# A change to a kernel

A Trainium2 kernel in raw Bass. Each change is traced through the code before it is run; then its result is given, and at the end why.

## The inputs

From the reference program:

~~~python
kernel_name = 'mk_adj_resnorm_d2_adj_r2_e33d61'
~~~

The reference program's inputs, by name, type and shape:

~~~text
x: float32 [1354, 256]
adj: int32 [1354, 1354]
L0_gnn_weight: float32 [256, 256]
L1_gnn_in_W: float32 [256, 256]
L1_gnn_in_b: float32 [256]
L1_gnn_out_W: float32 [256, 256]
L1_gnn_out_b: float32 [256]
L1_gnn_r_W: float32 [256, 768]
L1_gnn_r_b: float32 [256]
L1_gnn_z_W: float32 [256, 768]
L1_gnn_z_b: float32 [256]
L1_gnn_h_W: float32 [256, 768]
L1_gnn_h_b: float32 [256]
L1_gnn_o1_W: float32 [256, 256]
L1_gnn_o1_b: float32 [256]
L1_gnn_o2_W: float32 [256, 256]
L1_gnn_o2_b: float32 [256]
~~~

## The kernel

This version passes the check below. Parts that the changes do not touch are left out, as marked.

~~~python
from contextlib import ExitStack
import concourse.bass as bass
from concourse import mybir
ALU = mybir.AluOpType
ACT = mybir.ActivationFunctionType
AX_X = mybir.AxisListType.X
AX_XY = mybir.AxisListType.XY
F32 = mybir.dt.float32
F16 = mybir.dt.float16
I32 = mybir.dt.int32
P = 128
STEPS = 5
EPS = 1e-5
LO = 2048.0
# ... lines 15 to 17 left out
def gated_graph_net(nc: bass.Bass, x, adj, w0, in_W, in_b, out_W, out_b, r_W, r_b, z_W, z_b,
                    h_W, h_b, o1_W, o1_b, o2_W, o2_b, out):
    N, D = x.shape
    NC = -(-N // P)
    NF = N // P
    H = D // P
    TW = 512
    TILES = [(a, min(TW, N - a)) for a in range(0, N, TW)]
    NT = len(TILES)
    CPT = TW // P
    KC = 3 * H
    M6 = 3 * H
    G = M6 * P
    assert H == 2 and NT == 3 and r_W.shape == (D, 3 * D)
    def rows(c):
        return min(P, N - c * P)
    def chunks(t):
        return range(t * CPT, min((t + 1) * CPT, NC))
    def column_runs(t):
        c0, c1 = chunks(t)[0], chunks(t)[-1] + 1
        return [(P, c0, min(c1, NF))] + ([(rows(NF), NF, c1)] if c1 > NF else [])
    with ExitStack() as ctx:
        def sb(name, shape, dt=F32):
            return ctx.enter_context(nc.sbuf_tensor(name, shape, dt))
        def sem(name):
            return ctx.enter_context(nc.semaphore(name))
        A = sb("A", [P, NC, N], F16)
        AT = sb("AT", [P, NC, N], F16)
        X = sb("X", [P, NC, D])
        SnH = sb("SnH", [P, NC, D], F16)
        SnL = sb("SnL", [P, NC, D], F16)
        Sm = sb("Sm", [P, H, N])
        Wh = sb("Wh", [P, KC, G], F16)
        Wl = sb("Wl", [P, KC, G], F16)
        Wp = sb("Wp", [P, KC, G], F16)
        Oh = sb("Oh", [P, 2 * H, D], F16)
        Ol = sb("Ol", [P, 2 * H, D], F16)
        Op = sb("Op", [P, 2 * H, D], F16)
        ident = sb("ident", [P, P])
        ident16 = sb("ident16", [P, P], F16)
        b_gate = sb("b_gate", [P, M6])
        b_o1 = sb("b_o1", [P, H])
        b_o2 = sb("b_o2", [P, D])
        v_gate = sb("v_gate", [P, 2, M6])
        rdeg = sb("rdeg", [P, NC])
        cdeg = sb("cdeg", [P, NC])
        cdeg_parts = sb("cdeg_parts", [P, NC, NC])
        norm = sb("norm", [P, NC])
# ... lines 66 to 81 stand in the diff
        act_mem = sb("act_mem", [P, 4 * H * TW])
        gR, gZ, gH = (act_mem[:, q * H * TW:(q + 1) * H * TW].rearrange("p (k n) -> p k n", k=H)
                      for q in range(3))
        rs_mem = act_mem[:, 3 * H * TW:4 * H * TW].bitcast(F16).rearrange("p (s k n) -> p s k n", s=2, k=H)
        rsH, rsL = rs_mem[:, 0], rs_mem[:, 1]
        relu = act_mem[:, 0:NC * D].rearrange("p (c d) -> p c d", c=NC)
        XHL = act_mem[:, 0:NC * D].bitcast(F16).rearrange("p (s c d) -> p s c d", s=2, c=NC)
        gt_mem = sb("gt_mem", [P, 4 * G])
        gT = gt_mem[:, :].rearrange("p (k g) -> p k g", k=4)
        XB = gt_mem[:, 0:NC * D].rearrange("p (c d) -> p c d", c=NC)
        sf_mem = sb("sf_mem", [P, 2 * N])
# ... lines 93 to 100 stand in the diff
        io_W = act_mem[:, NC * D:NC * D + 4 * D].rearrange("p (w k m) -> p w k m", w=2, k=H)
        o_W = Dc[:, 0:4 * D].rearrange("p (w k m) -> p w k m", w=2, k=H)
        deg_rows = nc.dram_tensor("deg_rows", [2, N], F32).ap()
        ps = ctx.enter_context(nc.psum_tensor("ps", [P, 8, TW], F32))
        def ps16(b):
            return ps[:, b, :].bitcast(F16)
# ... lines 107 to 112 left out
        bias_in = sem("bias_in")
# ... lines 114 to 123 left out
        w_scale = sem("w_scale")
        v_sum = sem("v_sum")
        v_ready = sem("v_ready")
        x_hi = sem("x_hi")
        x_lo = sem("x_lo")
        at_psA = sem("at_psA")
        at_psB = sem("at_psB")
        at_sbA = sem("at_sbA")
        at_sbB = sem("at_sbB")
# ... lines 133 to 140 stand in the diff
        norm_ready = sem("norm_ready")
# ... lines 142 to 149 stand in the diff
        mv_ready = sem("mv_ready")
        clip_ready = sem("clip_ready")
        norm_root = sem("norm_root")
        std_ready = sem("std_ready")
        rstd_ready = sem("rstd_ready")
        x1_ready = sem("x1_ready")
        job_ps = sem("job_ps")
        w_hi = sem("w_hi")
        w_lo = sem("w_lo")
        w_p = sem("w_p")
        sm_ready = sem("sm_ready")
        deg_out = sem("deg_out")
        deg_in = sem("deg_in")
# ... lines 163 to 169 left out
        gate_pre = [sem(f"{g}_pre") for g in "rzh"]
# ... lines 171 to 175 left out
        s_hi = sem("s_hi")
        s_lo = sem("s_lo")
        tn_ps = sem("tn_ps")
        tn_hi = sem("tn_hi")
# ... lines 180 to 186 stand in the diff
        y2_ready = sem("y2_ready")
        st2_ready = sem("st2_ready")
        mv2_ready = sem("mv2_ready")
        std2_ready = sem("std2_ready")
        rstd2_ready = sem("rstd2_ready")
        out_ready = sem("out_ready")
# ... lines 193 to 200 stand in the diff
            g = [i for i, (a, b) in enumerate(XG) if a <= c < b][0]
            return g + 1 + (XG[g][1] > NF)
        def x_runs(g):
            a, b = XG[g]
            return [(P, a, min(b, NF))] + ([(rows(NF), NF, b)] if b > NF else [])
        def split_count(job):
            return 2 + [j for j in JOBS if j[0] != "state"].index(job) + 1
# ... lines 208 to 212 left out
        def _(sp):
            for g, (a, b) in enumerate(XG):
                full = min(b, NF)
                sp.dma_start(X[:, a:full, :], x[a * P:full * P, :].rearrange("(c p) d -> p c d", p=P)) \
                  .then_inc(x_in[g], 16)
                if full < b:
                    sp.dma_start(X[0:rows(full), full, :], x[full * P:N, :]).then_inc(x_in[g], 16)
# ... lines 220 to 236 left out
            sp.dma_start(Dr[:, :], deg_rows[0:1, :].to_broadcast([P, N])).then_inc(deg_in, 16)
            sp.wait_ge(job_ps, JOBS.index(("outw", 0)) + 1)
            sp.dma_start(Dc[:, :], deg_rows[1:2, :].to_broadcast([P, N])).then_inc(deg_in, 16)
            writes = 0
            for t in range(NT):
                a, b = chunks(t)[0], chunks(t)[-1] + 1
                full = min(b, NF)
                sp.wait_ge(out_ready, b)
# ... lines 245 to 247 left out
                if full < b:
                    sp.dma_start(out[full * P:N, :], XB[0:rows(full), full, :]).then_inc(out_written, 16)
# ... lines 250 to 252 left out
        def _(pool):
# ... lines 254 to 257 left out
            def load_rows(c):
                pool.dma_start(A[0:rows(c), c, :], adj[c * P:c * P + rows(c), :]).then_inc(adj_in[c], 16)
# ... lines 260 to 269 left out
            def lowered(n, w, hi):
                pool.wait_ge(w_hi, n)
                nc.gpsimd.tensor_scalar(w, hi, 1.0 / LO, None, ALU.mult).then_inc(w_p, 1)
# ... lines 273 to 282 left out
            pool.wait_ge(job_ps, len(JOBS))
            pool.wait_ge(bias_in, 16 * 7)
            for c in range(NC):
                r = rows(c)
                pool.wait_ge(x1_ready, c + 1)
# ... lines 288 to 290 left out
        def _(pe):
            mm = nc.tensor.matmul
            def adj_transposes(j):
                rj = rows(j)
                pe.wait_ge(adj_in[j], 16)
                if j >= 1:
# ... lines 297 to 300 left out
                    elif 4 <= kc < KC:
                        pe.wait_ge(w_lo, kc - 3)
# ... lines 303 to 344 left out
            for t in range(NT):
                row_products(NC - 1, [(0, t), (1, t)]).then_inc(sum_done, 1)
            pe.wait_ge(w0_in, 16)
            pe.wait_ge(at_sbA, NC)
# ... lines 349 to 360 stand in the diff
                    ins = mm(ps[0:r, L0_BANK[c], 0:D], Sm[:, k, c * P:c * P + r], w0_sb[:, k, :],
                             start=(k == 0), stop=(k == H - 1))
                ins.then_inc(l0_done, 1)
            pe.wait_ge(io_in, 16 * 4)
            pe.wait_ge(gate_T, 4)
            for j, (kind, k) in enumerate(JOBS):
                b = PAIRS[j % 4]
                if j < 4:
                    pe.wait_ge(relu_ready, L0_READ[j])
# ... lines 370 to 376 stand in the diff
                        for m in range(H):
                            ins = mm(ps[:, b + hf, 0:G // 2], io_W[:, w, m, kh * P:(kh + 1) * P],
                                     gT[:, w * H + m, hf * G // 2:(hf + 1) * G // 2],
                                     start=(m == 0), stop=(m == H - 1))
                elif kind == "outw":
                    for w in range(2):
                        for kk in range(H):
                            for m in range(H):
                                ins = nc.tensor.transpose(
                                    ps[:, b + w, kk * D + m * P:kk * D + (m + 1) * P],
                                    o_W[:, w, m, kk * P:(kk + 1) * P], ident[:, :])
                else:
                    for c in chunks(k):
                        r = rows(c)
                        pe.wait_ge(x1_ready, c + 1)
                        for hf in range(H):
# ... lines 393 to 400 stand in the diff
                    adjacency = AT if g < H else A
                    f = (g % H) * P
                    if drained is not None and g % H == 0:
                        pe.wait_ge(uv_hi, drained + g // H)
                        pe.wait_ge(uv_lo, drained + g // H)
                    for k in ks:
                        r = rows(k)
                        for part in (SnH, SnL):
                            ins = mm(ps[:, AGG + g, 0:n], part[0:r, k, f:f + P], adjacency[0:r, k, a:a + n],
                                     start=(first and k == ks[0] and part is SnH),
                                     stop=(last and k == ks[-1] and part is SnL))
                    if last and g % H == H - 1:
                        ins.then_inc(agg_done, 1)
            def gate_products(t, q, m, kcs, first, last):
                a, n = TILES[t]
                col = (q * H + m) * P
                for kc in kcs:
# ... lines 418 to 423 left out
                    for w, v in ((Wh, hi), (Wl, hi), (Wp, lo)):
                        ins = mm(ps[:, BANK[t][q] + m, 0:n], w[:, kc, col:col + P], v,
                                 start=(first and kc == kcs[0] and w is Wh),
                                 stop=(last and kc == kcs[-1] and w is Wp))
                return ins
            def state_transposes(t, hi_ready, lo_ready):
                for i, (part, ready) in enumerate(((SfH, hi_ready), (SfL, lo_ready))):
                    pe.wait_ge(*ready)
                    for c in chunks(t):
                        r = rows(c)
                        for hf in range(H):
                            at = (c % CPT) * D + hf * P
# ... lines 436 to 471 stand in the diff
                neighbours(2, range(NC), True, True, 6 * st + 3)
                pe.wait_ge(uv_hi, 6 * st + 5)
                pe.wait_ge(uv_lo, 6 * st + 5)
                state_transposes(0, (s_hi, NT * st + 4), (s_lo, NT * st + 4))
                gates(1, st)
                pe.wait_ge(tn_hi, 4 * st + 5)
# ... lines 478 to 484 stand in the diff
                a, n = TILES[t]
                for m in range(H):
                    for kk in range(H):
                        for w, v in ((Oh, SfH), (Ol, SfH), (Op, SfL)):
                            ins = mm(ps[:, O1_BANK[t] + m, 0:n], w[:, kk, m * P:(m + 1) * P],
                                     v[:, kk, a:a + n], start=(kk == 0 and w is Oh),
                                     stop=(kk == H - 1 and w is Op))
                ins.then_inc(o1_done, 1)
            def out2(t):
                pe.wait_ge(t_hi, t + 1)
                pe.wait_ge(t_lo, t + 1)
                for c in chunks(t):
# ... lines 497 to 505 stand in the diff
            out1(0)
            out1(1)
            pe.wait_ge(s_hi, NT * STEPS + 3)
            pe.wait_ge(s_lo, NT * STEPS + 3)
            out1(2)
            out2(0)
            pe.wait_ge(tanh_ready, 4)
# ... lines 513 to 515 left out
        def _(act):
            def copy(o, i, scale=1.0):
                return nc.scalar.activation(o, i, ACT.Copy, scale=scale)
            with nc.allow_non_contiguous_dma(reason="biases become columns, once"):
                for q, b in enumerate((r_b, z_b, h_b)):
                    act.dma_start(b_gate[:, q * H:(q + 1) * H], b.rearrange("(k p) -> p k", p=P)) \
                       .then_inc(bias_in, 16)
                act.dma_start(b_o1[:, :], o1_b.rearrange("(k p) -> p k", p=P)).then_inc(bias_in, 16)
            for i, b in enumerate((in_b, out_b)):
                act.dma_start(b_in[:, i, :], b.rearrange("(a d) -> a d", a=1).to_broadcast([P, D])) \
                   .then_inc(bias_in, 16)
            act.dma_start(b_o2[:, :], o2_b.rearrange("(a d) -> a d", a=1).to_broadcast([P, D])).then_inc(bias_in, 16)
            def x_high(g):
                for r, a, b in x_runs(g):
                    copy(XHL[0:r, 0, a:b, :], X[0:r, a:b, :], xscale[0:r, 0:1]).then_inc(x_hi, 1)
# ... lines 531 to 542 left out
            def gate_sixth(kc):
                act.wait_ge(gate_ps, kc + 1)
                both = ps[:, 6:8, 0:G // 2]
                if kc < 4:
                    copy(gT[:, kc, :].rearrange("p (a g) -> p a g", a=2), both).then_inc(gate_T, 1)
                else:
                    if kc == 4:
                        act.wait_ge(w_scale, 4)
                    copy(Wh[:, kc, :].rearrange("p (a g) -> p a g", a=2), both, wscale[:, 0:1]).then_inc(w_hi, 1)
# ... lines 552 to 558 left out
            for j in range(NC):
                if j >= AHEAD:
                    half_transposed(j)
# ... lines 562 to 573 stand in the diff
                    nc.scalar.activation(rstd[0:r, c0:c1], newton[0:r, 0, c0:c1], ACT.Sqrt).then_inc(done, 1)
            act.wait_ge(norm_ready, 1)
            for c in range(NC):
                r = rows(c)
# ... lines 578 to 605 stand in the diff
                    act.wait_ge(agg_done, 6 * st + 2 * t + s + 1)
                    copy(UVH[:, s * H:(s + 1) * H, a:a + n], ps[:, AGG + s * H:AGG + (s + 1) * H, 0:n], 1 / LO) \
                        .then_inc(uv_hi, 1)
            def gate(t, st, q, buf, func):
                a, n = TILES[t]
                for m in range(H):
                    act.wait_ge(gate_pre[q], 2 * NT * st + 2 * t + m + 1)
                    nc.scalar.activation(buf[:, m, 0:n], buf[:, m, 0:n], func, scale=wscale[:, 1:2],
                                         bias=b_gate[:, q * H + m:q * H + m + 1]).then_inc(gate_act[q], 1)
            def gates(t, st, before_h=None):
                a, n = TILES[t]
                gate(t, st, 0, gR, ACT.Sigmoid)
                act.wait_ge(rs_m, NT * st + t + 1)
                copy(rsH[:, :, 0:n], gR[:, :, 0:n], 1 / LO).then_inc(rs_hi, 1)
                gate(t, st, 1, gZ, ACT.Sigmoid)
                if before_h:
                    before_h()
                gate(t, st, 2, gH, ACT.Tanh)
                act.wait_ge(upd, 3 * NT * st + 3 * t + 3)
                copy(SfH[:, :, a:a + n], Sm[:, :, a:a + n], 1 / LO).then_inc(s_hi, 1)
            def state_nodes(t, count):
                act.wait_ge(tn_ps, count)
                c0, full = chunks(t)[0], min(chunks(t)[-1] + 1, NF)
                nf = full - c0
                copy(SnH[:, c0:full, :], ps16(TBANK[t])[:, 0:nf * D].rearrange("p (c d) -> p c d", c=nf), LO) \
                    .then_inc(tn_hi, 1)
                if full <= chunks(t)[-1]:
                    r = rows(full)
# ... lines 634 to 639 stand in the diff
                neighbours_hi(2, st)
                state_nodes(0, 6 * st + 3)
                gates(1, st)
                gates(2, st, lambda: state_nodes(1, 6 * st + 5))
            for t in range(NT):
                a, n = TILES[t]
                act.wait_ge(o1_done, t + 1)
# ... lines 647 to 656 stand in the diff
                return nc.vector.scalar_tensor_tensor(out=o, in0=hi, scalar=-LO, in1=full,
                                                      op0=ALU.mult, op1=ALU.add)
            dve.wait_ge(id_ready, 1)
            nc.vector.tensor_copy(ident16[:, :], ident[:, :]).then_inc(id16_ready, 1)
            def scales(out2, src, done):
                tmp = out2[:, 1:2]
                nc.vector.tensor_scalar(tmp.bitcast(I32), src.bitcast(I32), EXPONENT, None, ALU.bitwise_and) \
                    .then_inc(done, 1)
                dve.wait_ge(done, 1)
                nc.vector.tensor_scalar(tmp, tmp, LEAST, 1 / TOP, ALU.max, ALU.mult).then_inc(done, 1)
                dve.wait_ge(done, 2)
                nc.vector.reciprocal(out2[:, 0:1], tmp).then_inc(done, 2)
            nc.vector.memset(AT[:, NF, :], 0.0).then_inc(at_zero, 1)
            nc.vector.memset(peak[:, :], 0.0).then_inc(x_peak, 1)
            dve.wait_ge(x_peak, 1)
            for g, (c0, c1) in enumerate(XG):
                dve.wait_ge(x_in[g], 16 * (1 + (c1 > NF)))
                full = min(c1, NF)
# ... lines 675 to 680 left out
            def half_transposed(j):
# ... lines 682 to 684 left out
                nc.vector.tensor_copy(AT[:, 6:NF, j * P:j * P + rj], four[:, :, 0:rj]).then_inc(at_sbB, 1)
                if j == 0:
                    dve.wait_ge(at_zero, 1)
                nc.vector.tensor_copy(AT[0:rl, NF, j * P:j * P + rj],
                                      ps16(7)[0:rl, (NF - 6) * P:(NF - 6) * P + rj]).then_inc(at_sbB, 1)
# ... lines 690 to 694 left out
            def x_low(g):
                dve.wait_ge(x_hi, x_parts(XG[g][0]))
                for r, a, b in x_runs(g):
                    nc.vector.scalar_tensor_tensor(out=XHL[0:r, 1, a:b, :], in0=X[0:r, a:b, :],
                                                   scalar=xscale[0:r, 0:1], in1=XHL[0:r, 0, a:b, :],
                                                   op0=ALU.mult, op1=ALU.subtract).then_inc(x_lo, 1)
# ... lines 701 to 714 left out
            def other_peaks():
                dve.wait_ge(io_in, 16 * 4)
                for i, pair in enumerate((io_W, o_W)):
                    nc.vector.tensor_reduce(peak[:, 8 + i:9 + i], pair.rearrange("p w k m -> p (w k m)"), AX_X,
                                            ALU.max, apply_absolute_value=True).then_inc(w_peak, 1)
            def weight_scale():
# ... lines 721 to 723 left out
                nc.vector.scalar_tensor_tensor(out=peak_all[:, 8:9], in0=peak_all[:, 8:9], scalar=float(D),
                                               in1=peak_all[:, 5:6], op0=ALU.mult, op1=ALU.mult).then_inc(w_max, 1)
                dve.wait_ge(w_max, 2)
# ... lines 727 to 737 stand in the diff
                    nc.vector.tensor_tensor_reduce(junk[:, :], gates_raw[:, m, w * D:(w + 1) * D], b_in[:, w, :],
                                                   wscale[:, 0:1], 0.0, ALU.mult, ALU.add, v_gate[:, w, m:m + 1]) \
                        .then_inc(v_ready, 1)
# ... lines 741 to 744 left out
            for j in range(AHEAD, NC):
                half_transposed(j)
                if j - GATES_FROM in (4, 5):
                    kc = j - GATES_FROM
                    dve.wait_ge(w_hi, kc - 3)
                    nc.vector.scalar_tensor_tensor(
                        out=Wl[:, kc, :].rearrange("p (a g) -> p a g", a=2), in0=ps[:, 6:8, 0:G // 2],
                        scalar=wscale[:, 0:1], in1=Wh[:, kc, :].rearrange("p (a g) -> p a g", a=2),
                        op0=ALU.mult, op1=ALU.subtract).then_inc(w_lo, 1)
# ... lines 754 to 757 left out
            def exact_roots(y, v, r, c0, c1):
# ... lines 759 to 764 left out
                link(nc.vector.tensor_tensor(w, y, y, ALU.mult))
                link(nc.vector.scalar_tensor_tensor(out=w, in0=w, scalar=-0.5, in1=v, op0=ALU.mult, op1=ALU.mult))
                return nc.vector.scalar_tensor_tensor(out=y, in0=w, scalar=1.5, in1=y, op0=ALU.add, op1=ALU.mult)
            dve.wait_ge(cdeg_part, NC)
            nc.vector.tensor_reduce(cdeg[:, :], cdeg_parts[:, :, :], AX_X, ALU.add).then_inc(cdeg_ready, 1)
            dve.wait_ge(cdeg_ready, 1)
            nc.vector.tensor_scalar(newton[:, 0, :], cdeg[:, :], 1.0, None, ALU.max).then_inc(clip_ready, 1)
            dve.wait_ge(norm_root, 1)
# ... lines 773 to 786 stand in the diff
                for c in cs:
                    dve.wait_ge(s_stat, c + 1)
                    nc.vector.bn_aggr(mv[0:rows(c), c, :], stats[0:rows(c), c, :]).then_inc(s_mv, 1)
                for r, c0, c1 in column_runs(t):
                    dve.wait_ge(s_mv, c1)
                    nc.vector.tensor_scalar(newton[0:r, 0, c0:c1], mv[0:r, c0:c1, 1], EPS, None, ALU.add) \
                        .then_inc(s_var, 1)
# ... lines 794 to 811 stand in the diff
                    o, hi, full = (Ol[:, :, :].rearrange("p a d -> p (a d)"), Oh[:, :, :].rearrange("p a d -> p (a d)"),
# ... lines 813 to 837 stand in the diff
                    dve.wait_ge(uv_hi, 6 * st + 2 * t + s + 1)
                    low(UVL[:, s * H:(s + 1) * H, a:a + n], UVH[:, s * H:(s + 1) * H, a:a + n],
                        ps[:, AGG + s * H:AGG + (s + 1) * H, 0:n]).then_inc(uv_lo, 1)
            def gate(t, st, q, buf):
                a, n = TILES[t]
                dve.wait_ge(gate_done[q], NT * st + t + 1)
                for m in range(H):
                    nc.vector.scalar_tensor_tensor(
                        out=buf[:, m, 0:n], in0=Dr[:, a:a + n], scalar=v_gate[:, 0, q * H + m:q * H + m + 1],
                        in1=ps[:, BANK[t][q] + m, 0:n], op0=ALU.mult, op1=ALU.add).then_inc(gate_sum, 1)
                for m in range(H):
                    dve.wait_ge(gate_sum, 6 * NT * st + 6 * t + 2 * q + m + 1)
                    nc.vector.scalar_tensor_tensor(
                        out=buf[:, m, 0:n], in0=Dc[:, a:a + n], scalar=v_gate[:, 1, q * H + m:q * H + m + 1],
                        in1=buf[:, m, 0:n], op0=ALU.mult, op1=ALU.add).then_inc(gate_pre[q], 1)
            def gates(t, st, before_h=None):
                a, n = TILES[t]
                gate(t, st, 0, gR)
                dve.wait_ge(gate_act[0], 2 * NT * st + 2 * t + 2)
                nc.vector.tensor_tensor(gR[:, :, 0:n], gR[:, :, 0:n], Sm[:, :, a:a + n], ALU.mult) \
                    .then_inc(rs_m, 1)
                dve.wait_ge(rs_hi, NT * st + t + 1)
                low(rsL[:, :, 0:n], rsH[:, :, 0:n], gR[:, :, 0:n]).then_inc(rs_lo, 1)
                gate(t, st, 1, gZ)
                if before_h:
                    before_h()
                gate(t, st, 2, gH)
                dve.wait_ge(gate_act[2], 2 * NT * st + 2 * t + 2)
                nc.vector.scalar_tensor_tensor(out=gH[:, :, 0:n], in0=gH[:, :, 0:n], scalar=LO,
                                               in1=Sm[:, :, a:a + n], op0=ALU.mult,
                                               op1=ALU.subtract).then_inc(upd, 1)
                dve.wait_ge(gate_act[1], 2 * NT * st + 2 * t + 2)
                dve.wait_ge(upd, 3 * NT * st + 3 * t + 1)
                nc.vector.tensor_tensor(gH[:, :, 0:n], gH[:, :, 0:n], gZ[:, :, 0:n], ALU.mult).then_inc(upd, 1)
                dve.wait_ge(upd, 3 * NT * st + 3 * t + 2)
                nc.vector.tensor_tensor(Sm[:, :, a:a + n], Sm[:, :, a:a + n], gH[:, :, 0:n], ALU.add) \
                    .then_inc(upd, 1)
                dve.wait_ge(s_hi, NT * st + 3 + t + 1)
                low(SfL[:, :, a:a + n], SfH[:, :, a:a + n], Sm[:, :, a:a + n]).then_inc(s_lo, 1)
            def state_nodes(t, count):
                dve.wait_ge(tn_ps, count)
                c0, full = chunks(t)[0], min(chunks(t)[-1] + 1, NF)
                nf = full - c0
                b = ps16(TBANK[t] + 1)
                nc.vector.tensor_copy(SnL[:, c0:full, :], b[:, 0:nf * D].rearrange("p (c d) -> p c d", c=nf)) \
                    .then_inc(tn_lo, 1)
# ... lines 884 to 895 stand in the diff
                gates(1, st)
# ... lines 897 to 907 stand in the diff
                    bank, at = (2, 0, 4)[t] + (c % CPT) // 2, (c % 2) * D
# ... lines 909 to 919 stand in the diff
                last_norm(t)
_INS = ['x', 'adj', 'L0_gnn_weight', 'L1_gnn_in_W', 'L1_gnn_in_b', 'L1_gnn_out_W', 'L1_gnn_out_b',
        'L1_gnn_r_W', 'L1_gnn_r_b', 'L1_gnn_z_W', 'L1_gnn_z_b', 'L1_gnn_h_W', 'L1_gnn_h_b',
        'L1_gnn_o1_W', 'L1_gnn_o1_b', 'L1_gnn_o2_W', 'L1_gnn_o2_b']
def kernel(**inputs):
# ... lines 925 to 930 left out
    for name in _INS:
        a = _np.ascontiguousarray(inputs[name])
        arrays[f"in_{name}_dram"] = a
        args.append(nc.dram_tensor(f"in_{name}_dram", a.shape, _mybir.dt.from_np(a.dtype),
                                   kind="ExternalInput").ap())
# ... lines 936 to 940 left out
~~~

## The check

Each version is built for the chip and then run in the instruction-level simulator with its race detector on. The run must end, and the outputs must be finite and agree with the reference within bounds. A version can fail by a data race, a semaphore race, a deadlock, NaN or inf, wrong values, a read of memory that it has not written, or a refusal by the build. The simulator fills memory that was never written with NaN and refuses most reads of bytes that still belong to an earlier tile.

## Change 1, to the kernel above

~~~diff
--- before.py
+++ after.py
@@ -66,16 +66,18 @@
         stats = sb("stats", [P, NC, 6])
         mv = sb("mv", [P, NC, 2])
         rstd = sb("rstd", [P, NC])
+        shift = sb("shift", [P, NC])
         newton = sb("newton", [P, 2, NC])
         peak = sb("peak", [P, 10])
         peak_all = sb("peak_all", [P, 10])
         junk = sb("junk", [P, D])
         xscale = sb("xscale", [P, 2])
-        wscale = sb("wscale", [P, 2])
+        wscale = sb("wscale", [P, 3])
         uv = sb("uv", [P, 4 * N])
         UVH = uv[:, 0:2 * N].bitcast(F16).rearrange("p (k n) -> p k n", k=2 * H)
         UVL = uv[:, 2 * N:4 * N].bitcast(F16).rearrange("p (k n) -> p k n", k=2 * H)
         gates_raw = uv[:, 0:3 * H * 3 * D].rearrange("p (k m) -> p k m", k=3 * H)
+        b_in = uv[:, 9 * H * D:9 * H * D + 2 * D].rearrange("p (w d) -> p w d", w=2)
         Tm = uv[:, 0:2 * N].rearrange("p (k n) -> p k n", k=H)
         TH = uv[:, 2 * N:3 * N].bitcast(F16).rearrange("p (k n) -> p k n", k=H)
         TL = uv[:, 3 * N:4 * N].bitcast(F16).rearrange("p (k n) -> p k n", k=H)
@@ -93,8 +95,6 @@
         SfH = sf_mem[:, 0:N].bitcast(F16).rearrange("p (k n) -> p k n", k=H)
         SfL = sf_mem[:, N:2 * N].bitcast(F16).rearrange("p (k n) -> p k n", k=H)
         w0_sb = sf_mem[:, 0:2 * D].rearrange("p (k m) -> p k m", k=H)
-        b_in = SnL[:, :, :].rearrange("p c d -> p (c d)")[:, 0:4 * D].bitcast(F32) \
-            .rearrange("p (w d) -> p w d", w=2)
         Dr = sb("Dr", [P, N])
         Dc = sb("Dc", [P, N])
         row_copy = Dr[:, 0:N // 2].bitcast(F16)
@@ -133,8 +133,7 @@
         gate_ps = sem("gate_ps")
         gate_T = sem("gate_T")
         sum_done = sem("sum_done")
-        sum_act = sem("sum_act")
-        sum_dve = sem("sum_dve")
+        sum_read = sem("sum_read")
         l0_done = sem("l0_done")
         rdeg_ready = sem("rdeg_ready")
         cdeg_ready = sem("cdeg_ready")
@@ -142,8 +141,8 @@
         relu_ready = sem("relu_ready")
         res_ready = sem("res_ready")
         stat_ready = sem("stat_ready")
-        agg_ready = sem("agg_ready")
-        agg2_ready = sem("agg2_ready")
+        mv_part = sem("mv_part")
+        mv2_part = sem("mv2_part")
         norm_exact = sem("norm_exact")
         x_peak_part = sem("x_peak_part")
         w_max = sem("w_max")
@@ -180,7 +179,7 @@
         tn_lo = sem("tn_lo")
         o1_done = sem("o1_done")
         tanh_ready = sem("tanh_ready")
-        tm_ready = sem("tm_ready")
+        shift_ready = sem("shift_ready")
         t_hi = sem("t_hi")
         t_lo = sem("t_lo")
         o2_done = sem("o2_done")
@@ -193,8 +192,8 @@
         out_written = sem("out_written")
         AHEAD, GATES_FROM = 3, 4
         L0_BANK = [(6 + c) % 8 for c in range(NC)]
-        JOBS = [("outw", 0), ("fuse", 0), ("state", 0), ("fuse", 1), ("state", 1), ("fuse", 2),
-                ("state", 2), ("fuse", 3)]
+        JOBS = [("outw", 0), ("fuse", 0), ("fuse", 1), ("state", 0), ("fuse", 2), ("state", 1),
+                ("fuse", 3), ("state", 2)]
         PAIRS = [2, 4, 6, 0]
         L0_READ = [6, 8, 10, NC]
         def x_parts(c):
@@ -349,12 +348,10 @@
             pe.wait_ge(at_sbB, 2 * NC)
             for c in range(NC):
                 r = rows(c)
-                if c == 0:
-                    pe.wait_ge(sum_act, 1)
-                elif c == CPT:
-                    pe.wait_ge(sum_dve, 1)
-                elif c == 6:
-                    pe.wait_ge(sum_act, 2)
+                if c % CPT == 0:
+                    pe.wait_ge(sum_read, c // CPT + 1)
+                elif c == 4 + 2:
+                    pe.wait_ge(sum_read, 3)
                 elif c >= 8:
                     pe.wait_ge(relu_ready, c - 7)
                 for k in range(H):
@@ -370,7 +367,7 @@
                 elif JOBS[j - 4][0] != "state":
                     pe.wait_ge(w_lo, split_count(JOBS[j - 4]))
                 else:
-                    pe.wait_ge(sm_ready, JOBS[j - 4][1] + 1)
+                    pe.wait_ge(s_hi, JOBS[j - 4][1] + 1)
                 if kind == "fuse":
                     w, kh = divmod(k, H)
                     for hf in range(2):
@@ -393,8 +390,8 @@
                             ins = nc.tensor.transpose(ps[:, b + hf, (c % CPT) * P:(c % CPT) * P + r],
                                                       X[0:r, c, hf * P:(hf + 1) * P], ident[0:r, 0:r])
                 ins.then_inc(job_ps, 1)
-            pe.wait_ge(w_lo, split_count(JOBS[-1]))
-            pe.wait_ge(sm_ready, NT)
+            pe.wait_ge(s_hi, 2)
+            pe.wait_ge(w_lo, split_count(("fuse", 3)))
             def neighbours(t, ks, first, last, drained=None):
                 a, n = TILES[t]
                 for g in range(2 * H):
@@ -436,36 +433,40 @@
                             ins = nc.tensor.transpose(ps16(TBANK[t] + i)[0:r, at:at + P],
                                                       part[:, hf, c * P:c * P + r], ident16[:, :])
                     ins.then_inc(tn_ps, 1)
-            def gates(t, st, between=None):
+            def gates(t, st):
                 for q in range(2):
                     for m in range(H):
                         ins = gate_products(t, q, m, range(KC), True, True)
                     ins.then_inc(gate_done[q], 1)
-                if between:
-                    between()
                 if t < 2:
                     pe.wait_ge(gate_pre[0], 2 * NT * st + 2 * t + 2)
                 else:
                     pe.wait_ge(gate_pre[1], 2 * NT * st + 2 * t)
                 for m in range(H):
                     gate_products(t, 2, m, range(2 * H), True, False)
+                if t == 2:
+                    state_transposes(1, (s_hi, NT * st + 5), (s_lo, NT * st + 5))
+                    pe.wait_ge(gate_pre[1], 2 * NT * st + 2 * t + 2)
                 pe.wait_ge(rs_hi, NT * st + t + 1)
                 pe.wait_ge(rs_lo, NT * st + t + 1)
                 for m in range(H):
                     ins = gate_products(t, 2, m, range(2 * H, KC), False, True)
                 ins.then_inc(gate_done[2], 1)
             with pe.Fori(0, STEPS) as st:
+                pe.wait_ge(tn_hi, 4 * st + 1)
+                pe.wait_ge(tn_lo, 4 * st + 1)
+                neighbours(0, range(0, CPT), True, False)
                 pe.wait_ge(tn_hi, 4 * st + 2)
                 pe.wait_ge(tn_lo, 4 * st + 2)
-                neighbours(0, range(0, 2 * CPT - 2), True, False)
+                neighbours(0, range(CPT, 2 * CPT - 2), False, False)
                 state_transposes(2, (s_hi, NT * st + 3), (s_lo, NT * st + 3))
                 neighbours(0, range(2 * CPT - 2, 2 * CPT), False, False)
                 pe.wait_ge(tn_hi, 4 * st + 4)
                 pe.wait_ge(tn_lo, 4 * st + 4)
                 neighbours(0, range(2 * CPT, NC), False, True)
                 neighbours(1, range(NC), True, True, 6 * st + 1)
-                pe.wait_ge(w_p, split_count(JOBS[-1]))
-                pe.wait_ge(w_lo, split_count(JOBS[-1]))
+                pe.wait_ge(w_p, split_count(("fuse", 3)))
+                pe.wait_ge(w_lo, split_count(("fuse", 3)))
                 pe.wait_ge(uv_hi, 6 * st + 2)
                 pe.wait_ge(uv_lo, 6 * st + 2)
                 gates(0, st)
@@ -478,7 +479,7 @@
                 pe.wait_ge(tn_lo, 4 * st + 5)
                 pe.wait_ge(uv_hi, 6 * st + 6)
                 pe.wait_ge(uv_lo, 6 * st + 6)
-                gates(2, st, lambda: state_transposes(1, (s_hi, NT * st + 5), (s_lo, NT * st + 5)))
+                gates(2, st)
             O1_BANK = (0, 4, 6)
             O2_BANK = (2, 0, 4)
             def out1(t):
@@ -497,9 +498,9 @@
                     r = rows(c)
                     bank, at = O2_BANK[t] + (c % CPT) // 2, (c % 2) * D
                     for kk in range(H):
-                        for v, w in ((TH, Oh), (TH, Ol), (TL, Op)):
+                        for v, w in ((TH, Oh), (TH, Ol), (TL, Oh)):
                             ins = mm(ps[0:r, bank, at:at + D], v[:, kk, c * P:c * P + r], w[:, H + kk, :],
-                                     start=(kk == 0 and w is Oh), stop=(kk == H - 1 and w is Op))
+                                     start=(kk == 0 and w is Oh and v is TH), stop=(kk == H - 1 and v is TL))
                     ins.then_inc(o2_done, 1)
             pe.wait_ge(tn_hi, 4 * STEPS + 2)
             pe.wait_ge(tn_lo, 4 * STEPS + 2)
@@ -562,12 +563,12 @@
                 if 0 <= j - GATES_FROM < KC:
                     gate_sixth(j - GATES_FROM)
                 row_sums(j)
+            for t in range(NT):
+                a, n = TILES[t]
+                act.wait_ge(sum_done, t + 1)
+                copy(Sm[:, :, a:a + n], ps[:, 2 * t:2 * t + 2, 0:n]).then_inc(sum_read, 1)
             act.wait_ge(clip_ready, 1)
             nc.scalar.activation(norm[:, :], newton[:, 0, :], ACT.Sqrt).then_inc(norm_root, 1)
-            for t in (0, 2):
-                a, n = TILES[t]
-                act.wait_ge(sum_done, t + 1)
-                copy(Sm[:, :, a:a + n], ps[:, 2 * t:2 * t + 2, 0:n]).then_inc(sum_act, 1)
             def roots(t, mv_done, done):
                 for r, c0, c1 in column_runs(t):
                     act.wait_ge(mv_done, t + 1 + (c1 > NF))
@@ -578,28 +579,40 @@
                 act.wait_ge(l0_done, c + 1)
                 nc.scalar.activation(relu[0:r, c, :], ps[0:r, L0_BANK[c], 0:D],
                                      ACT.Relu, scale=norm[0:r, c:c + 1]).then_inc(relu_ready, 1)
-                if c == 2 * CPT - 1:
-                    roots(0, mv_ready, std_ready)
-            for j, (kind, k) in enumerate(JOBS):
+            def weights_high(kind, k):
+                j = JOBS.index((kind, k))
                 b = PAIRS[j % 4]
-                if kind == "state":
-                    a, n = TILES[k]
-                    if k < 2:
-                        roots(k + 1, mv_ready, std_ready)
-                        cs = chunks(k)
-                        act.wait_ge(x1_ready, cs[-1] + 1)
-                        copy(SnH[:, cs[0]:cs[-1] + 1, :], X[:, cs[0]:cs[-1] + 1, :], LO).then_inc(tn_hi, 1)
-                    act.wait_ge(job_ps, j + 1)
-                    copy(SfH[:, :, a:a + n], ps[:, b:b + 2, 0:n]).then_inc(s_hi, 1)
-                    copy(Sm[:, :, a:a + n], ps[:, b:b + 2, 0:n], LO).then_inc(sm_ready, 1)
-                elif kind == "fuse":
-                    act.wait_ge(job_ps, j + 1)
-                    copy(Wh[:, k, :].rearrange("p (a g) -> p a g", a=2), ps[:, b:b + 2, 0:G // 2],
-                         wscale[:, 0:1]).then_inc(w_hi, 1)
+                act.wait_ge(job_ps, j + 1)
+                if kind == "fuse":
+                    o, full = Wh[:, k, :].rearrange("p (a g) -> p a g", a=2), ps[:, b:b + 2, 0:G // 2]
                 else:
-                    act.wait_ge(job_ps, j + 1)
-                    copy(Oh[:, :, :].rearrange("p a d -> p (a d)"),
-                         ps[:, b:b + 2, :].rearrange("p a n -> p (a n)"), wscale[:, 0:1]).then_inc(w_hi, 1)
+                    o, full = (Oh[:, :, :].rearrange("p a d -> p (a d)"),
+                               ps[:, b:b + 2, :].rearrange("p a n -> p (a n)"))
+                copy(o, full, wscale[:, 0:1]).then_inc(w_hi, 1)
+            def first_nodes(t):
+                cs = chunks(t)
+                act.wait_ge(x1_ready, cs[-1] + 1)
+                copy(SnH[:, cs[0]:cs[-1] + 1, :], X[:, cs[0]:cs[-1] + 1, :], LO).then_inc(tn_hi, 1)
+            def first_features(t):
+                j = JOBS.index(("state", t))
+                b = PAIRS[j % 4]
+                a, n = TILES[t]
+                act.wait_ge(job_ps, j + 1)
+                copy(Sm[:, :, a:a + n], ps[:, b:b + 2, 0:n], LO).then_inc(sm_ready, 1)
+                copy(SfH[:, :, a:a + n], ps[:, b:b + 2, 0:n]).then_inc(s_hi, 1)
+            weights_high("outw", 0)
+            roots(0, mv_ready, std_ready)
+            weights_high("fuse", 0)
+            first_nodes(0)
+            weights_high("fuse", 1)
+            first_features(0)
+            roots(1, mv_ready, std_ready)
+            weights_high("fuse", 2)
+            first_nodes(1)
+            first_features(1)
+            roots(2, mv_ready, std_ready)
+            weights_high("fuse", 3)
+            first_features(2)
             def neighbours_hi(t, st):
                 a, n = TILES[t]
                 for s in range(2):
@@ -634,6 +647,7 @@
                     copy(SnH[0:r, full, :], ps16(TBANK[t])[0:r, nf * D:(nf + 1) * D], LO).then_inc(tn_hi, 1)
             with act.Fori(0, STEPS) as st:
                 state_nodes(2, 6 * st + 1)
+                act.wait_ge(v_ready, 2 * M6)
                 neighbours_hi(0, st)
                 neighbours_hi(1, st)
                 gates(0, st)
@@ -647,10 +661,15 @@
                 for m in range(H):
                     nc.scalar.activation(Tm[:, m, a:a + n], ps[:, (0, 4, 6)[t] + m, 0:n], ACT.Tanh,
                                          scale=wscale[:, 1:2], bias=b_o1[:, m:m + 1]).then_inc(tanh_ready, 1)
-                act.wait_ge(tm_ready, t + 1)
-                copy(TH[:, :, a:a + n], Tm[:, :, a:a + n], 1 / LO).then_inc(t_hi, 1)
+                act.wait_ge(tanh_ready, 2 * t + 2)
+                copy(TH[:, :, a:a + n], Tm[:, :, a:a + n], LO).then_inc(t_hi, 1)
             for t in range(NT):
                 roots(t, mv2_ready, std2_ready)
+                for c in chunks(t):
+                    r = rows(c)
+                    act.wait_ge(shift_ready, t + 1 + (c >= NF))
+                    nc.scalar.activation(XB[0:r, c, :], XB[0:r, c, :], ACT.Identity, scale=rstd[0:r, c:c + 1],
+                                         bias=shift[0:r, c:c + 1]).then_inc(out_ready, 1)
         @block.vector
         def _(dve):
             def low(o, hi, full):
@@ -727,11 +746,11 @@
                 nc.vector.tensor_reduce(peak_all[:, 4:5], peak_all[:, 5:10], AX_X, ALU.max).then_inc(w_max, 1)
                 dve.wait_ge(w_max, 3)
                 scales(wscale, peak_all[:, 4:5], w_scale)
-            def bias_vectors(i):
-                if i == 0:
-                    dve.wait_ge(bias_in, 16 * 7)
-                    dve.wait_ge(w_scale, 4)
-                for n in range(4 * i, 4 * i + 4):
+                nc.vector.tensor_scalar(wscale[:, 2:3], wscale[:, 1:2], 1.0 / LO, None, ALU.mult).then_inc(w_scale, 1)
+            def bias_vectors():
+                dve.wait_ge(bias_in, 16 * 7)
+                dve.wait_ge(w_scale, 5)
+                for n in range(2 * M6):
                     w, m = divmod(n, M6)
                     if n:
                         dve.wait_ge(v_ready, n)
@@ -773,14 +792,8 @@
             exact_roots(norm, newton, P, 0, NC).then_inc(norm_exact, 1)
             dve.wait_ge(norm_exact, 1)
             nc.vector.tensor_scalar(norm[:, :], norm[:, :], xscale[:, 1:2], None, ALU.mult).then_inc(norm_ready, 1)
-            bias_vectors(0)
-            dve.wait_ge(sum_done, 2)
-            a, n = TILES[1]
-            nc.vector.tensor_copy(Sm[:, :, a:a + n], ps[:, 2:4, 0:n]).then_inc(sum_dve, 1)
-            bias_vectors(1)
-            bias_vectors(2)
-            def layer_norm(t, src, dst, sems):
-                s_stat, s_mv, s_var, s_std, s_rstd, s_out = sems
+            def moments(t, src, sems):
+                s_stat, s_mv, s_var, s_std, s_rstd = sems
                 cs = chunks(t)
                 for c in cs:
                     nc.vector.bn_stats(stats[0:rows(c), c, :], src[0:rows(c), c, :]).then_inc(s_stat, 1)
@@ -794,18 +807,18 @@
                 for r, c0, c1 in column_runs(t):
                     dve.wait_ge(s_std, t + 1 + (c1 > NF))
                     exact_roots(rstd, newton, r, c0, c1).then_inc(s_rstd, 1)
-                for c in cs:
-                    r = rows(c)
-                    dve.wait_ge(s_rstd, t + 1 + (c >= NF))
-                    nc.vector.tensor_scalar(dst[0:r, c, :], src[0:r, c, :], mv[0:r, c, 0:1], rstd[0:r, c:c + 1],
-                                            ALU.subtract, ALU.mult).then_inc(s_out, 1)
             def first_norm(t):
                 dve.wait_ge(res_ready, chunks(t)[-1] + 1)
-                layer_norm(t, X, X, (stat_ready, agg_ready, mv_ready, std_ready, rstd_ready, x1_ready))
-            def fused_low(j, k):
-                b = PAIRS[j % 4]
-                dve.wait_ge(w_hi, split_count(JOBS[j]))
-                if JOBS[j][0] == "fuse":
+                moments(t, X, (stat_ready, mv_part, mv_ready, std_ready, rstd_ready))
+                for c in chunks(t):
+                    r = rows(c)
+                    dve.wait_ge(rstd_ready, t + 1 + (c >= NF))
+                    nc.vector.tensor_scalar(X[0:r, c, :], X[0:r, c, :], mv[0:r, c, 0:1], rstd[0:r, c:c + 1],
+                                            ALU.subtract, ALU.mult).then_inc(x1_ready, 1)
+            def weights_low(kind, k):
+                b = PAIRS[JOBS.index((kind, k)) % 4]
+                dve.wait_ge(w_hi, split_count((kind, k)))
+                if kind == "fuse":
                     o, hi, full = (Wl[:, k, :].rearrange("p (a g) -> p a g", a=2),
                                    Wh[:, k, :].rearrange("p (a g) -> p a g", a=2), ps[:, b:b + 2, 0:G // 2])
                 else:
@@ -813,25 +826,30 @@
                                    ps[:, b:b + 2, :].rearrange("p a n -> p (a n)"))
                 nc.vector.scalar_tensor_tensor(out=o, in0=full, scalar=wscale[:, 0:1], in1=hi,
                                                op0=ALU.mult, op1=ALU.subtract).then_inc(w_lo, 1)
-            def first_state(t):
-                a, n = TILES[t]
-                if t < 2:
-                    dve.wait_ge(tn_hi, t + 1)
-                    c0, c1 = chunks(t)[0], chunks(t)[-1] + 1
-                    nc.vector.scalar_tensor_tensor(
-                        out=SnL[:, c0:c1, :], in0=X[:, c0:c1, :], scalar=LO, in1=SnH[:, c0:c1, :],
-                        op0=ALU.mult, op1=ALU.subtract).then_inc(tn_lo, 1)
-                dve.wait_ge(sm_ready, t + 1)
+            def first_nodes(t):
+                dve.wait_ge(tn_hi, t + 1)
+                c0, c1 = chunks(t)[0], chunks(t)[-1] + 1
+                nc.vector.scalar_tensor_tensor(
+                    out=SnL[:, c0:c1, :], in0=X[:, c0:c1, :], scalar=LO, in1=SnH[:, c0:c1, :],
+                    op0=ALU.mult, op1=ALU.subtract).then_inc(tn_lo, 1)
+            def first_features(t):
+                a, n = TILES[t]
                 dve.wait_ge(s_hi, t + 1)
                 low(SfL[:, :, a:a + n], SfH[:, :, a:a + n], Sm[:, :, a:a + n]).then_inc(s_lo, 1)
             first_norm(0)
-            for j, (kind, k) in enumerate(JOBS):
-                if kind == "state":
-                    if k < 2:
-                        first_norm(k + 1)
-                    first_state(k)
-                else:
-                    fused_low(j, k)
+            weights_low("outw", 0)
+            weights_low("fuse", 0)
+            first_nodes(0)
+            weights_low("fuse", 1)
+            first_norm(1)
+            first_features(0)
+            first_nodes(1)
+            weights_low("fuse", 2)
+            first_norm(2)
+            first_features(1)
+            weights_low("fuse", 3)
+            first_features(2)
+            bias_vectors()
             def neighbours_lo(t, st):
                 a, n = TILES[t]
                 for s in range(2):
@@ -884,12 +902,12 @@
                 if full <= chunks(t)[-1]:
                     r = rows(full)
                     nc.vector.tensor_copy(SnL[0:r, full, :], b[0:r, nf * D:(nf + 1) * D]).then_inc(tn_lo, 1)
-            dve.wait_ge(deg_in, 32)
-            dve.wait_ge(v_ready, 2 * M6)
             with dve.Fori(0, STEPS) as st:
                 state_nodes(2, 6 * st + 2)
                 neighbours_lo(0, st)
                 neighbours_lo(1, st)
+                dve.wait_ge(deg_in, 32)
+                dve.wait_ge(v_ready, 2 * M6)
                 gates(0, st)
                 neighbours_lo(2, st)
                 state_nodes(0, 6 * st + 4)
@@ -897,11 +915,10 @@
                 gates(2, st, lambda: state_nodes(1, 6 * st + 6))
             def split_tanh(t):
                 a, n = TILES[t]
-                dve.wait_ge(tanh_ready, 2 * t + 2)
-                nc.vector.tensor_scalar(Tm[:, :, a:a + n], Tm[:, :, a:a + n], LO, None, ALU.mult) \
-                    .then_inc(tm_ready, 1)
                 dve.wait_ge(t_hi, t + 1)
-                low(TL[:, :, a:a + n], TH[:, :, a:a + n], Tm[:, :, a:a + n]).then_inc(t_lo, 1)
+                nc.vector.scalar_tensor_tensor(out=TL[:, :, a:a + n], in0=Tm[:, :, a:a + n], scalar=LO,
+                                               in1=TH[:, :, a:a + n], op0=ALU.mult, op1=ALU.subtract) \
+                    .then_inc(t_lo, 1)
             def last_norm(t):
                 for c in chunks(t):
                     r = rows(c)
@@ -909,11 +926,16 @@
                     dve.wait_ge(o2_done, min(c // 2 * 2 + 2, NC))
                     dve.wait_ge(xb_ready, c + 1)
                     nc.vector.scalar_tensor_tensor(out=XB[0:r, c, :], in0=ps[0:r, bank, at:at + D],
-                                                   scalar=wscale[0:r, 1:2],
+                                                   scalar=wscale[0:r, 2:3],
                                                    in1=XB[0:r, c, :], op0=ALU.mult, op1=ALU.add) \
                         .then_inc(y2_ready, 1)
                 dve.wait_ge(y2_ready, chunks(t)[-1] + 1)
-                layer_norm(t, XB, XB, (st2_ready, agg2_ready, mv2_ready, std2_ready, rstd2_ready, out_ready))
+                moments(t, XB, (st2_ready, mv2_part, mv2_ready, std2_ready, rstd2_ready))
+                for r, c0, c1 in column_runs(t):
+                    dve.wait_ge(rstd2_ready, t + 1 + (c1 > NF))
+                    nc.vector.scalar_tensor_tensor(out=shift[0:r, c0:c1], in0=mv[0:r, c0:c1, 0], scalar=-1.0,
+                                                   in1=rstd[0:r, c0:c1], op0=ALU.mult, op1=ALU.mult) \
+                        .then_inc(shift_ready, 1)
             for t in range(NT):
                 split_tanh(t)
             for t in range(NT):
~~~

### Trace

1. Diff inventory, in order.
 - Storage: new `shift`; `wscale` grows to 3 columns; `b_in` moves from `SnL` to the tail of `uv`.
 - Semaphores: `sum_act`/`sum_dve` become `sum_read`; `agg_ready`/`agg2_ready` become `mv_part`/`mv2_part`; `tm_ready` goes; `shift_ready` comes.
 - `JOBS` is reordered, which moves the bank pairs.
 - PE layer-0 loop: the bank and `Sm` waits are rewritten.
 - PE jobs: reuse after a state job now waits `s_hi`; the closing waits are `s_hi` 2 and `w_lo` of fuse 3.
 - PE `gates`: `between` becomes an inline `state_transposes(1)`. The step start waits `tn_hi` 1, then 2.
 - PE `out2`: `Op` becomes `Oh` on `TL`.
 - ACT: all three sum copies come first; jobs are unrolled; `v_ready` wait; `TH` scaled by `LO`; final normalisation with Identity.
 - DVE: `wscale[:, 2:3]`, `bias_vectors` moved, `layer_norm` split, jobs unrolled, step-start waits moved, `TL` and `shift` computed.

2. Sizes. `AT[:, 6:NF]` is filled from a view named `four`, and `L0_READ = [6, 8, 10, NC]`, so NF = 10 and NC = 11 fit. Independently, `NT == 3` with TW = 512 gives N > 1024, hence NC ≥ 9. CPT = 4, H = 2, D = 256.

3. Does `b_in` fit in `uv`? `gates_raw` ends at 3·2·768 = 4608, equal to 9·H·D. `b_in` ends at 5120. With NF = 10 and NC = 11, N ≥ 1281 and 4N ≥ 5124. It fits without touching `gates_raw`. Later overwriters are `UVH` (ACT, after `act.wait_ge(v_ready, 2 * M6)`) and `UVL` (DVE, after a `uv_hi` wait that follows it). Both come after the bias reads, so the new home is ordered.

4. `wscale[:, 2:3]`: `scales` increments 1, 1, 2, reaching 4; the new op makes 5. Can a wait for 4 pass on the new op alone? 2 + 1 = 3, so the reciprocal is still required. The new op reads column 1, finished under `dve.wait_ge(done, 2)`. `bias_vectors` waits 5, ahead of the later DVE use in `last_norm`.

5. Layer-0 loop, by hand. `L0_BANK = [(6 + c) % 8 ...]`: c = 0..7 use banks 6, 7, 0, 1, 2, 3, 4, 5; c = 8, 9, 10 use 6, 7, 0. The sum of tile t sits in banks 2t, 2t+1, and ACT copies them in order with `.then_inc(sum_read, 1)`.
 - c = 0: `c % CPT == 0`, waits `sum_read` 1. `Sm` tile 0 is written, and banks 0 and 1 are free for c = 2, 3.
 - c = 4: waits `sum_read` 2. `Sm` tile 1 is written and banks 2, 3 are free.
 - c = 6: waits 3. Banks 4, 5 are free.
 - c = 8: 8 % 4 = 0, so the first branch is taken again and waits `sum_read` 3, already passed at c = 6. The branch `elif c >= 8: pe.wait_ge(relu_ready, c - 7)` is not reached.
 - c = 9 waits `relu_ready` 2; c = 10 waits 3.

6. Does c = 8 need that lost wait? It writes `ps[0:r, 6, 0:D]`, the bank that holds chunk 0's product. ACT reads it with `nc.scalar.activation(relu[0:r, c, :], ps[0:r, L0_BANK[c], 0:D], ...)` at c = 0, incrementing `relu_ready`. The old chain tested `c == 0`, `c == CPT`, `c == 6`, so c = 8 fell through to `relu_ready` 1. Now it does not.

7. Does another line order PE's c = 8 after ACT's c = 0 read? Between c = 1 and c = 8 PE waits only on `sum_read`. ACT issues all three sum copies before `act.wait_ge(clip_ready, 1)`, the norm root, `act.wait_ge(norm_ready, 1)` and the first Relu. So `sum_read` 3 precedes the read and says nothing about it. The `l0_done` wait is in the other direction. Nothing orders the pair: a matmul with `start` into bank 6 against a ScalarE read of the same partitions and columns. The Trainium skill's PSUM page says engines are not arbitrated on a bank × quadrant, and such an overlap raises a collision and can corrupt the read. Moreover ACT's first Relu waits for the DVE chain of Newton operations, so PE can well have replaced chunk 0's product by then; chunk 0's Relu would get chunk 8's rows.

8. Could a hang come earlier? The sum copies wait only on `sum_done`, which PE increments before layer 0. For the jobs, j = 4, 5, 6 wait `w_lo` 3, 4, 5 for outw, fuse 0, fuse 1 (`split_count` gives 3..7), and j = 7 waits `s_hi` 1. ACT runs `roots(0)` after outw and `first_nodes(0)` after `x1_ready` 4; DVE runs `first_norm(0)` first, so `x1_ready` comes. `roots(1)` follows state 0, and `roots(2)` follows state 1, whose `x1_ready` 8 comes from `first_norm(1)`. No cycle shows.

9. Remaining values. `out2` sums `TH*Oh + TH*Ol + TL*Oh`, with `TH` and `TL` splitting LO·tanh; `wscale[:, 2:3]` divides by LO. `start` needs `v is TH`, so `TL` does not restart the group. `s_hi` is incremented after the `Sm` copy on the same ACT queue, reading the same banks. `state_transposes(2)` waits `s_hi` 3. AGG and TBANK stand in left-out lines, so the bank overlap at the step start cannot be settled here.

10. Final normalisation: `shift` = -mean·rstd, awaited by `shift_ready`, with `t + 1 + (c >= NF)` covering the extra run of tile 2. The Identity ACTIVATE takes [P, 1] scale and bias, which is legal.

11. Weighing. Ranked first is the unordered pair on PSUM bank 6 (PE chunk 8 write, ACT chunk 0 read): it exists on every schedule and is met in layer 0, before the jobs and the loop. Wrong values would follow from it, but the race detector should speak first. No build refusal was found in the printed lines. The forecast is a data race.

Verdict before the run: it fails with a data race (chance of passing: 4 in 100).

### Result

The version failed with a data race.

~~~text
PsumBankConflict: PSUM bank conflict (core 0): Activation READ(ps) and the earlier PE WRITE(ps) both use PSUM bank 6, partitions 0-31, and nothing orders them: the earlier instruction is PE instruction #307 and engine Activation is only synchronized with PE instructions through #291.
Prior Instruction I-552 :  PE Matmult out=[dt.float32@ps_set+3072:[[4096, 128], [1, 256]]] in=[dt.float32@sf_mem_set+256:[[2708, 128], [1, 256]], dt.float32@Sm_set+2378:[[2708, 128], [1, 128]]] start_tensor_calc=False stop_tensor_calc=True tile_size=(128, 128) tile_position=(0, 0)  update:S[l0_done]++1
Current Instruction I-1547 : ACT Activation wait:S[l0_done]>=1 out=[dt.float32@act_mem_set:[[4096, 128], [1, 256]]] in=[dt.float32@ps_set+3072:[[4096, 128], [1, 256]], 0, dt.float32@norm_set:[[11, 128], [1, 1]], 0] func=ActivationFunctionType.Relu  update:S[relu_ready]++1
~~~

## Trying a fix

Steps 5 to 7 found this fault. `Sm_set+2378` is 1354 + 8 * 128, so PE #307 is chunk 8, `k` = 1; Activation I-1547 is chunk 0's Relu, synchronized through #291 only. Chunk 8 must again reach `pe.wait_ge(relu_ready, c - 7)`.

~~~diff
--- before.py
+++ after.py
@@ -349,5 +349,5 @@
             for c in range(NC):
                 r = rows(c)
-                if c % CPT == 0:
+                if c in (0, CPT):
                     pe.wait_ge(sum_read, c // CPT + 1)
                 elif c == 4 + 2:
~~~

Chunk 8 now waits `relu_ready` 1, so chunk 0's read of bank 6 precedes the write; `sum_read` 3 was already awaited at chunk 6. No cycle arises: chunk 0's Relu needs `l0_done` 1, issued earlier, and `norm_ready`, which needs no layer-0 product. The remaining risk is a fault hidden behind this one, likely in the step loop, where `AGG` and `TBANK` are not printed. A pass is expected. Chance of passing: 88 in 100.

The patched version passed the check.

The run confirms that sending c = 8 back to the `relu_ready` guard is enough for the check; the patched version was not run on a chip. The patch cures the fault. It drops only a repeated wait for `sum_read` 3, already met at c = 6, and no part of the change. It gives up the overlap of chunk 8's product with chunk 0's Relu, which was the fault. With NC = 11, no other chunk from 8 on is a multiple of CPT.

## Why change 1 failed

The rule that decides is that a PSUM bank × quadrant may be written again by one engine only when another engine's read of it is ordered before the write, and the Trainium skill's PSUM page adds that the chip does not arbitrate one bank × quadrant between engines. Before the change the tests were `c == 0`, `c == CPT` and `c == 6`, so c = 8 fell through to `elif c >= 8`.

The trace in hindsight. The forecast was right. Step 5 decided it by running c = 8 by hand and finding the first branch taken, and steps 6 and 7 showed that no other printed line orders the pair.

Step 2's sizes were partly inferred. The message confirms them: `norm_set` has row 11, so NC = 11, and `sf_mem_set` has row 2708 = 2N, so N = 1354. The region `uv` is then 5416 wide, above the 5120 of step 3. Step 3's list of overwriters is inexact for `b_in`, which lies at 4608 to 5120: `UVH` ends at 2708 and reaches only `gates_raw`, while `UVL` (2708 to 5416) and, after the loop, `TL` (4062 to 5416) cover `b_in`. Its conclusion stands, since DVE writes both after its `uv_hi` waits, which follow `act.wait_ge(v_ready, 2 * M6)`.

Step 9 left the AGG and TBANK overlap open on left-out lines. The patched version keeps those lines, and its pass means that the simulator finds no conflict there. The pass also supports what steps 3, 4, 8, 9 and 10 concluded.

To carry over. When an `if`/`elif` chain of waits is generalised, as from `c == CPT` to `c % CPT == 0`, run every index through it, and check that none now takes an earlier branch and skips the wait guarding reuse of its PSUM bank.
